# Post-attention phase: Vector and GpSimd instruction order per block, with a two-buffer FFN residual for the third layernorm

A Trainium2 kernel in raw Bass, reviewed for correctness before it was run.

## The reference

~~~python
import numpy as np
import jax
import jax.numpy as jnp
def _softmax(x, axis=-1):
    return jax.nn.softmax(x, axis=axis)
def _gelu(x):
    return jax.nn.gelu(x, approximate=True)
def _silu(x):
    return jax.nn.silu(x)
def _sigmoid(x):
    return jax.nn.sigmoid(x)
def _layernorm(x, axis=-1, eps=1e-05):
    m = jnp.mean(x, axis=axis, keepdims=True)
    v = jnp.var(x, axis=axis, keepdims=True)
    return (x - m) / jnp.sqrt(v + eps)
def _scatter_add(tgt, idx, src, axis=0):
    return tgt.at[idx].add(src)
def _segment_sum(src, seg, n):
    return jax.ops.segment_sum(src, seg, n)
kernel_name = 'mk_decoder_postln_d1_seqx_r8_ecb255'
def setup_inputs(seed: int=0):
    np.random.seed(seed)
    _w = jnp.asarray
    def _rec_inputs():
        import jax
        import jax.numpy as jnp
        _rk = jax.random.key(seed)
        x = 0.0003765 + 1 * jax.random.normal(jax.random.fold_in(_rk, 1), (8, 128, 256), jnp.float32)
        _lenS = 128 - jax.random.randint(jax.random.fold_in(_rk, 7), (8,), 0, max(1, 128 // 4) + 1, jnp.int32)
        _lenS2 = 128 - jax.random.randint(jax.random.fold_in(_rk, 8), (8,), 0, max(1, 128 // 4) + 1, jnp.int32)
        _ctx_2048P = jax.random.normal(jax.random.fold_in(_rk, 11), (8, 16, 256), jnp.float32)
        _ctx_2048c = jax.random.dirichlet(jax.random.fold_in(_rk, 511), 0.3 * jnp.ones((16,), jnp.float32), (8, 128))
        _ctx_2048t = jnp.einsum('bsk,bkd->bsd', _ctx_2048c, _ctx_2048P)
        _ctx_2048t = _ctx_2048t * jax.lax.rsqrt(jnp.mean(jnp.square(_ctx_2048t)) + 1e-12) * 0.953939
        ctx_2048 = -0.000292821 + 1.00034 * (_ctx_2048t + 0.3 * jax.random.normal(jax.random.fold_in(_rk, 611), (8, 128, 256), jnp.float32))
        return (x, ctx_2048)
    x, ctx_2048 = _rec_inputs()
    def _L0_attn_setup():
        import jax, jax.numpy as jnp
        import numpy as np
        B, S, D = (2, 256, 256)
        H, KVH, DH = (16, 4, 128)
        WIN = 128
        THETA = 10000.0
        def _rotate_half(t):
            half = t.shape[-1] // 2
            return jnp.concatenate([-t[..., half:], t[..., :half]], axis=-1)
        def _rope_tables(seq_len, head_dim, theta, dtype):
            inv_freq = 1.0 / theta ** (jnp.arange(0, head_dim, 2, dtype=jnp.float32) / head_dim)
            freqs = jnp.arange(seq_len, dtype=jnp.float32)[:, None] * inv_freq[None, :]
            cos = jnp.repeat(jnp.cos(freqs), 2, axis=-1).astype(dtype)
            sin = jnp.repeat(jnp.sin(freqs), 2, axis=-1).astype(dtype)
            return (cos[None, :, None, :], sin[None, :, None, :])
        key = jax.random.key(seed)
        ks = jax.random.split(key, 5)
        return {'x': jax.random.normal(ks[0], (B, S, D), dtype=jnp.float32), 'Wq': jax.random.normal(ks[1], (H * DH, D), dtype=jnp.float32) * 0.02, 'Wk': jax.random.normal(ks[2], (KVH * DH, D), dtype=jnp.float32) * 0.02, 'Wv': jax.random.normal(ks[3], (KVH * DH, D), dtype=jnp.float32) * 0.02, 'Wo': jax.random.normal(ks[4], (D, H * DH), dtype=jnp.float32) * 0.02}
    _L0_attn_all = _L0_attn_setup()
    _L0_attn_in = {k: v for k, v in _L0_attn_all.items() if k in ('Wq', 'Wk', 'Wv', 'Wo')}
    del _L0_attn_all
    def _L0_xattn_setup():
        import jax, jax.numpy as jnp
        import numpy as np
        key = jax.random.key(seed)
        k1, k2, k3, k4, k5 = jax.random.split(key, 5)
        B, D_MODEL, L = (2, 128, 256)
        HEAD_DIM = 8
        H = D_MODEL // HEAD_DIM
        return {'k': jax.random.normal(k1, (B, D_MODEL, L), dtype=jnp.float32), 'v': jax.random.normal(k2, (B, D_MODEL, L), dtype=jnp.float32), 'q': jax.random.normal(k3, (B, D_MODEL, L), dtype=jnp.float32), 'ssm_kernel': jax.random.normal(k4, (H, L), dtype=jnp.float32), 'D': jax.random.normal(k5, (H,), dtype=jnp.float32), 'head_dim': HEAD_DIM}
    _L0_xattn_all = _L0_xattn_setup()
    _L0_xattn_in = {k: v for k, v in _L0_xattn_all.items() if k in ('ssm_kernel', 'D')}
    del _L0_xattn_all
    def _L0_ffn_setup():
        import jax, jax.numpy as jnp
        import numpy as np
        import math
        N_EMBD = 256
        N_HEAD = 16
        HEAD_DIM = N_EMBD // N_HEAD
        B, T = (2, 256)
        key = jax.random.key(seed)
        k1, k2, k3 = jax.random.split(key, 3)
        x = jax.random.normal(k1, (B, T, N_EMBD), dtype=jnp.float32)
        W_gate = jax.random.normal(k2, (N_HEAD, N_EMBD), dtype=jnp.float32) * 0.02
        W_qkv = jax.random.normal(k3, (3 * N_EMBD, N_EMBD), dtype=jnp.float32) * 0.02
        return {'x': x, 'W_gate': W_gate, 'W_qkv': W_qkv}
    _L0_ffn_all = _L0_ffn_setup()
    _L0_ffn_in = {k: v for k, v in _L0_ffn_all.items() if k in ('W_gate', 'W_qkv')}
    del _L0_ffn_all
    return {'x': x, 'ctx_2048': ctx_2048, 'L0_attn_Wq': _L0_attn_in['Wq'], 'L0_attn_Wk': _L0_attn_in['Wk'], 'L0_attn_Wv': _L0_attn_in['Wv'], 'L0_attn_Wo': _L0_attn_in['Wo'], 'L0_xattn_ssm_kernel': _L0_xattn_in['ssm_kernel'], 'L0_xattn_D': _L0_xattn_in['D'], 'L0_ffn_W_gate': _L0_ffn_in['W_gate'], 'L0_ffn_W_qkv': _L0_ffn_in['W_qkv']}
def reference(x, ctx_2048, L0_attn_Wq, L0_attn_Wk, L0_attn_Wv, L0_attn_Wo, L0_xattn_ssm_kernel, L0_xattn_D, L0_ffn_W_gate, L0_ffn_W_qkv):
    import jax
    import jax.numpy as jnp
    def _L0_attn_ref(x, Wq, Wk, Wv, Wo):
        import jax, jax.numpy as jnp
        import numpy as np
        B, S, D = (2, 256, 256)
        H, KVH, DH = (16, 4, 128)
        WIN = 128
        THETA = 10000.0
        def _rotate_half(t):
            half = t.shape[-1] // 2
            return jnp.concatenate([-t[..., half:], t[..., :half]], axis=-1)
        def _rope_tables(seq_len, head_dim, theta, dtype):
            inv_freq = 1.0 / theta ** (jnp.arange(0, head_dim, 2, dtype=jnp.float32) / head_dim)
            freqs = jnp.arange(seq_len, dtype=jnp.float32)[:, None] * inv_freq[None, :]
            cos = jnp.repeat(jnp.cos(freqs), 2, axis=-1).astype(dtype)
            sin = jnp.repeat(jnp.sin(freqs), 2, axis=-1).astype(dtype)
            return (cos[None, :, None, :], sin[None, :, None, :])
        b, s, _ = x.shape
        q = (x @ Wq.T).reshape(b, s, H, DH)
        k = (x @ Wk.T).reshape(b, s, KVH, DH)
        v = (x @ Wv.T).reshape(b, s, KVH, DH)
        cos, sin = _rope_tables(s, DH, THETA, x.dtype)
        q = q * cos + _rotate_half(q) * sin
        k = k * cos + _rotate_half(k) * sin
        groups = H // KVH
        k = jnp.repeat(k, groups, axis=2)
        v = jnp.repeat(v, groups, axis=2)
        q = q.transpose(0, 2, 1, 3)
        k = k.transpose(0, 2, 1, 3)
        v = v.transpose(0, 2, 1, 3)
        scale = DH ** (-0.5)
        scores = jnp.einsum('bhqd,bhkd->bhqk', q, k) * scale
        iq = jnp.arange(s)[:, None]
        ik = jnp.arange(s)[None, :]
        mask = iq >= ik - WIN
        scores = jnp.where(mask[None, None, :, :], scores, jnp.float32(-jnp.inf).astype(scores.dtype))
        attn = jax.nn.softmax(scores, axis=-1)
        out = jnp.einsum('bhqk,bhkd->bhqd', attn, v)
        out = out.transpose(0, 2, 1, 3).reshape(b, s, H * DH)
        return out @ Wo.T
    def _L0_xattn_ref(k, v, q, ssm_kernel, D, head_dim):
        import jax, jax.numpy as jnp
        import numpy as np
        B, HD, L = k.shape
        H = HD // head_dim
        fft_size = 2 * L
        k_ = k.reshape(B, H, head_dim, L)
        v_ = v.reshape(B, H, head_dim, L)
        q_ = q.reshape(B, H, head_dim, L)
        kv = jnp.einsum('bhil,bhjl->bijhl', k_, v_)
        kv_f = jnp.fft.rfft(kv, n=fft_size)
        kernel_f = jnp.fft.rfft(ssm_kernel, n=fft_size)
        y = jnp.fft.irfft(kv_f * kernel_f, n=fft_size)[..., :L]
        out = y + kv * D[None, None, None, :, None]
        out = jnp.einsum('bijhl,bhil->bjhl', out, q_)
        out = jnp.transpose(out, (0, 2, 1, 3)).reshape(B, H * head_dim, L)
        return out.astype(k.dtype)
    def _L0_ffn_ref(x, W_gate, W_qkv):
        import jax, jax.numpy as jnp
        import numpy as np
        import math
        N_EMBD = 256
        N_HEAD = 16
        HEAD_DIM = N_EMBD // N_HEAD
        B, T = (2, 256)
        Bb, Tt, C = x.shape
        H, hd = (N_HEAD, HEAD_DIM)
        gating = jax.nn.softmax(x @ W_gate.T, axis=-1)
        idx = jnp.argmax(gating, axis=-1)
        indicator = jax.nn.one_hot(idx, H, dtype=gating.dtype)
        top1_val = jnp.max(gating, axis=-1, keepdims=True)
        gating_top1 = indicator * top1_val
        qkv = x @ W_qkv.T
        q, k, v = jnp.split(qkv, 3, axis=-1)
        k = k.reshape(Bb, Tt, H, hd)
        v = v.reshape(Bb, Tt, H, hd)
        k_shared = jnp.einsum('bth,bthd->btd', indicator, k)
        v_shared = jnp.einsum('bth,bthd->btd', gating_top1, v)
        q = q.reshape(Bb, Tt, H, hd).transpose(0, 2, 1, 3)
        att = jnp.einsum('bhqd,bkd->bhqk', q, k_shared) * (1.0 / math.sqrt(hd))
        causal = jnp.tril(jnp.ones((Tt, Tt), dtype=bool))
        att = jnp.where(causal[None, None, :, :], att, -jnp.inf)
        att = jax.nn.softmax(att, axis=-1)
        y = jnp.einsum('bhqk,bkd->bhqd', att, v_shared)
        y = y.transpose(0, 2, 1, 3).reshape(Bb, Tt, C)
        return y
    x = _layernorm(x + _L0_attn_ref(x, L0_attn_Wq, L0_attn_Wk, L0_attn_Wv, L0_attn_Wo), axis=-1)
    x = _layernorm(x + _L0_xattn_ref(ctx_2048, ctx_2048, x, L0_xattn_ssm_kernel, L0_xattn_D, 8), axis=-1)
    x = _layernorm(x + _L0_ffn_ref(x, L0_ffn_W_gate, L0_ffn_W_qkv), axis=-1)
    return x
_drawn_inputs = setup_inputs
def setup_inputs(seed=0):
    import zlib
    import numpy as np
    out = dict(_drawn_inputs(seed))
    spreads = {}
    factors = {'L0_attn_Wq': 8.0, 'L0_attn_Wk': 8.0, 'L0_ffn_W_gate': 7.076, 'L0_ffn_W_qkv': 7.053}
    for name, (base, spread) in spreads.items():
        noise = np.random.default_rng([zlib.crc32(name.encode()), seed]).standard_normal(out[name].shape)
        drawn = base * np.exp(spread * noise) if base else spread * noise
        out[name] = jnp.asarray(drawn.astype(out[name].dtype))
    for name, factor in factors.items():
        out[name] = (out[name] * factor).astype(out[name].dtype)
    return out
~~~

## The kernel before

This version passed the check below.

Parts that the change does not touch are left out, as marked.

~~~python
import concourse.bass as bass
from concourse import mybir
from contextlib import ExitStack
FP32 = mybir.dt.float32
BF16 = mybir.dt.bfloat16
FP32R = mybir.dt.float32r
ALU = mybir.AluOpType
ACT = mybir.ActivationFunctionType
AX = mybir.AxisListType
P = 128
NB = 8
D = 256
C = D // P
NG = 4
HG = 4
NH = NG * HG
NS = 2
BH = NB // NS
TOK = BH * P
UNITS = NG * NS
XH = 16
HD = 8
NPAIR = HD * (HD + 1) // 2
PAIR_AT = [sum(HD - e for e in range(d)) for d in range(HD)]
FH = 16
FD = 16
FB = P // FD
FC = 4
CW = FC * FD
YW = 32
EPS = 1e-5
CONV = 4
COLS = ["K", "Q0", "Q1", "Q2", "Q3", "V"]
FRONT = ["K", "Q0", "Q1", "Q2", "Q3", "V", "C0"]
BODY = ["K", "Q0", "Q1", "Q2", "Q3", "C1", "C2", "C3", "C0", "V"]
LAST = ["C1", "C2", "C3"]
ROPED = ["K", "Q0", "Q1", "Q2", "Q3"]
def decoder_kernel(nc, xt_d, x_d, wqkv_d, wo_d, toep_d, dcoef_d, ctx_d, wf_d, cos_d, sin_d, ident_d,
                   anti_d, causal_d, blocks_d, ties_d, out_d):
    ctx = ExitStack()
    with ctx:
        def sb(name, shape, dt=FP32):
            return ctx.enter_context(nc.sbuf_tensor(name, shape, dt))
        def sem(name):
            return ctx.enter_context(nc.semaphore(name))
        x_raw = sb("x_raw", [P, C, TOK])
        x_hi = sb("x_hi", [P, NS, C, TOK], FP32R)
        x_lo = sb("x_lo", [P, NS, C, TOK], FP32R)
# ... lines 49 to 71 left out
        vT = sb("vT", [P, TOK])
        v_tok = sb("v_tok", [P, 2, TOK])
        rot = sb("rot", [P, 2, TOK])
        t_cos = sb("t_cos", [P, 2, TOK])
# ... lines 76 to 82 left out
        head_lo = sb("head_lo", [P, 2, HG * P], FP32R)
        stats = sb("stats", [P, BH, 6])
        mean_var1 = sb("mean_var1", [P, NB, 2])
        rstd1 = sb("rstd1", [P, NB])
        stats_of = [sb(f"stats{n}", [P, 6]) for n in (2, 3)]
        mean_var_of = [sb(f"mean_var{n}", [P, 2]) for n in (2, 3)]
        var_eps1 = sb("var_eps1", [P, NB])
        var_eps_of = [sb(f"var_eps{n}", [P, 1]) for n in (2, 3)]
        rstd_of = [sb(f"rstd{n}", [P, 1]) for n in (2, 3)]
        half_pow = sb("half_pow", [P, BH])
        carrier = sb("carrier", [P, 1])
        prod = q_rope[:, :, :, :].rearrange("p n h t -> p n (h t)").rearrange(
            "p n (a j i) -> p n a j i", j=HD, i=HD)
        kblock = x_hi[:, :, :, :].rearrange("p j n (h k) -> p j n h k", k=P)
        wf = sb("wf", [P, C, 3 * D + FH])
        qmix = rot[:, :, 0:D]
        mixT = t_cos[:, :, 0:D]
        x2T = k_rope[:, :, 0:D]
        qf = w_hi[:, :, 0:FC * P].rearrange("p j (c t) -> p j c t", t=P)
        gate = sb("gate", [P, FH])
        gexp = sb("gexp", [P, FH])
        gneg = sb("gneg", [P, 1])
        gsum = sb("gsum", [P, 1])
        gprob = sb("gprob", [P, 1])
        gscore = sb("gscore", [P, FH])
        gbest = sb("gbest", [P, 1])
        chosen = sb("chosen", [P, FH])
        kv_masked = x_raw[:, 0, :].rearrange("p (n d h) -> p n d h", n=2, h=FH)
        kv_shared = sb("kv_shared", [P, 2, FD])
        krep = x_raw[:, 1, 0:P].rearrange("p (h d) -> p h d", d=FD)
        ksT = x_raw[:, 1, P:2 * P]
        ksT_hi = sb("ksT_hi", [P, P], FP32R)
        ksT_lo = sb("ksT_lo", [P, P], FP32R)
        vext = sb("vext", [P, NB, YW])
        yT = vT[:, :]
        yden = sb("yden", [P, FH])
        ynorm = x_raw[:, 1, 2 * P:4 * P].rearrange("p (h d) -> p h d", d=FD)
        bank = [ctx.enter_context(nc.psum_tensor(f"bank{i}", [P, 512], FP32)) for i in range(8)]
        proj_bank = [bank[0], bank[1]]
        score_bank = [bank[2], bank[3]]
        probT_bank, headT_bank = bank[4], bank[5]
        acc_bank = [bank[6], bank[7]]
        front_bank = dict(zip(FRONT, [bank[0], bank[1], bank[6], bank[7], bank[4], bank[0], bank[1]]))
        fscore_bank = [bank[4], bank[5]]
        fprobT_bank = [bank[2], bank[3]]
        mix_bank, tf_bank, kvf_bank, y_bank = bank[0], bank[1], bank[6], bank[7]
        in_xt = sem("in_xt")
        x_hi_done = sem("x_hi_done")
        x_lo_done = sem("x_lo_done")
        w_hi_done = sem("w_hi_done")
        w_lo_done = sem("w_lo_done")
        wo_hi_done = sem("wo_hi_done")
        wo_lo_done = sem("wo_lo_done")
        in_w_first = sem("in_w_first")
        in_w = sem("in_w")
        in_wo = sem("in_wo")
        in_trig = sem("in_trig")
        in_ident = sem("in_ident")
        in_toep = [sem("in_toep0"), sem("in_toep1")]
        in_skip = sem("in_skip")
        in_ctx = sem("in_ctx")
        in_x = sem("in_x")
        in_ffn = sem("in_ffn")
        mask_done = sem("mask_done")
        const_set = sem("const_set")
        toep_done = sem("toep_done")
        proj_done = sem("proj_done")
        rot_done = sem("rot_done")
        cos_done = sem("cos_done")
        sin_done = sem("sin_done")
        rope_done = sem("rope_done")
        vT_done = sem("vT_done")
        v_turned = sem("v_turned")
# ... lines 156 to 171 left out
        ln2 = [sem(f"ln2_{n}") for n in ("sum", "stats", "aggr", "eps", "rstd", "out")]
        ln3 = [sem(f"ln3_{n}") for n in ("sum", "stats", "aggr", "eps", "rstd", "out")]
        x1T_done = sem("x1T_done")
        qmix_done = sem("qmix_done")
# ... lines 176 to 213 left out
        def proj_count(u, i):
            return len(FRONT) + len(BODY) * u + i + 1
        def item_bank(i):
            return proj_bank[(len(FRONT) + i) % 2]
        def rope_count(u_next, name):
            return len(ROPED) * u_next + ROPED.index(name) + 1
        def rope_parity(j_next, name):
            return (len(ROPED) * j_next + ROPED.index(name)) % 2
        def two_back(eng, done, n, k):
            if k >= 2:
                eng.wait_ge(done, 4 * n + k - 1)
        def at_least(eng, done, n, back):
            if not (isinstance(n, int) and n < back):
                eng.wait_ge(done, n - back + 1)
        block = ctx.enter_context(nc.Block())
# ... lines 229 to 237 left out
        NEAR, FAR = range(0, HD // 2), range(HD // 2, HD)
        def pair_products(eng, b, j, distances):
# ... lines 240 to 242 left out
            for d in distances:
# ... lines 244 to 246 left out
                if d:
                    last = eng.tensor_tensor(pr[:, :, d:d + (n - 1) * (HD + 1) + 1:HD + 1],
                                             y[:, :, at:at + n], q[:, :, d:HD], ALU.mult)
            return last
        @block.sync
        def _(sp):
            def load_toep(u, j):
                if not (isinstance(u, int) and u <= 1):
                    sp.wait_ge(proj_done, proj_count(u - 2, BODY.index("C3")))
                sp.dma_start(toep[:, j, :, :], toep_d[:, bass.ds(2 * u, 2), :]).then_inc(in_toep[j], 16)
            sp.dma_start(x_raw[:, :, :], xt_d[:, 0, :, :]).then_inc(in_xt, 16)
            sp.dma_start(cos[:, :], cos_d).then_inc(in_trig, 16)
            sp.dma_start(sin[:, :], sin_d).then_inc(in_trig, 16)
# ... lines 260 to 264 left out
            sp.wait_ge(x_lo_done, 1)
            sp.dma_start(x_raw[:, :, :], xt_d[:, 1, :, :]).then_inc(in_xt, 16)
            sp.dma_start(wo_raw[:, :, :], wo_d[:, 0:HG, :]).then_inc(in_wo, 16)
            load_toep(1, 1)
# ... lines 269 to 280 left out
            for b in range(NB):
                sp.wait_ge(ln3[5], b + 1)
                sp.dma_start(out_d[b, :, :], x[:, b, :]).then_inc(stored, 16)
            sp.wait_ge(stored, 16 * NB)
        @block.tensor
        def _(pe):
            def project(j, name, out, first=False):
                col = COLS.index(name) * P
                for n, (wp, xp) in enumerate(((w_hi, x_hi), (w_hi, x_lo), (w_lo, x_hi))):
                    if first and n == 1:
                        pe.wait_ge(x_lo_done, 1)
                    if first and n == 2:
                        pe.wait_ge(w_lo_done, 1)
                    for c in range(C):
                        last = pe.matmul(out[:, :], wp[:, c, col:col + P], xp[:, j, c, :],
                                         start=(c + n == 0), stop=(c == C - 1 and n == 2))
                last.then_inc(proj_done, 1)
            def v_turn(u_next, out):
# ... lines 299 to 311 left out
            def scores(u, j, k):
                if k == 0:
                    pe.wait_ge(rope_done, len(ROPED) * (u + 1))
                if isinstance(u, int) and 4 * u + k < 2:
                    pass
                else:
# ... lines 318 to 352 left out
            def unit(v, j, has_next, has_more):
                u = 2 * v + j
                items = BODY if has_next else LAST
                def item(name):
                    if name not in items:
                        return
                    i = items.index(name)
                    bank_free(u, items, i)
# ... lines 361 to 366 left out
                    else:
                        if name == "K" and j == 0:
                            pe.wait_ge(x_lo_done, 2)
                        if name in ("K", "Q2") and j == 1:
                            pe.wait_ge(w_lo_done, 2 * v + (3 if name == "K" else 4))
                        project(1 - j, name, item_bank(i))
# ... lines 373 to 381 left out
                def values(k):
# ... lines 383 to 386 left out
                    if k:
                        pe.wait_ge(head_lo_done, t)
                    pe.matmul(headT_bank[:, :], v_tok[:, j, k * P:(k + 1) * P], probT[:, k % 2, :],
                              start=True, stop=True).then_inc(pv_done, 1)
                def output(k):
# ... lines 392 to 395 left out
                    for h in range(HG):
                        for n, (hp, wp) in enumerate(((head_hi, wo_hi), (head_hi, wo_lo),
                                                      (head_lo, wo_hi))):
                            last = pe.matmul(acc_bank[k // 2][:, (k % 2) * D:(k % 2 + 1) * D],
                                             hp[:, k % 2, h * P:(h + 1) * P], wp[:, 4 * v + h, :],
                                             start=(h + n == 0), stop=(h == HG - 1 and n == 2))
                    last.then_inc(wo_done, 1)
                if not has_next:
# ... lines 404 to 427 left out
                    output(3)
                    return
                item("K")
                turn(0)
# ... lines 432 to 456 left out
            def x1_turn(b, j):
                pe.wait_ge(ln1[4], b + 1)
                if isinstance(b, int) and b == 1:
                    pe.wait_ge(qmix_done, 1)
                else:
# ... lines 462 to 466 left out
            def mix_turn(b, j):
                pe.wait_ge(mixT_done, b + 1)
                pe.wait_ge(qmix_done, NB if isinstance(b, int) and b == NB - 1 else b + 2)
                for c in range(C):
                    last = pe.transpose(mix_bank[:, c * P:(c + 1) * P], mixT[:, j, c * P:(c + 1) * P],
# ... lines 472 to 494 left out
            def query_project(b, j):
                if isinstance(b, int) and b == 0:
                    pe.wait_ge(gate_done, 1)
                else:
# ... lines 499 to 504 left out
            def key_turn(b):
                pe.wait_ge(krep_done, b + 1)
                if isinstance(b, int) and b == 0:
                    pe.wait_ge(qf_lo_done, 1)
                pe.transpose(tf_bank[:, 0:P], krep[:, :, :].rearrange("p n d -> p (n d)"),
# ... lines 510 to 601 left out
        def _(act):
# ... lines 603 to 616 left out
            act.wait_ge(in_xt, 16)
            act.copy(x_hi[:, 0, :, :], x_raw[:, :, :]).then_inc(x_hi_done, 1)
            split_w(0, 0, None)
            split_w(0, 1, None)
# ... lines 621 to 631 left out
            def copy_v(u_next, j_next, bank_in):
                act.wait_ge(v_turned, u_next + 1)
                act.copy(v_tok[:, j_next, :], bank_in[:, :]).then_inc(v_done, 1)
            def conv_copy(j, i, h, bank_in, count):
                act.wait_ge(proj_done, count)
# ... lines 637 to 652 left out
            act.wait_ge(in_xt, 32)
            act.copy(x_hi[:, 1, :, :], x_raw[:, :, :]).then_inc(x_hi_done, 1)
            copy_vT(front_bank["V"], FRONT.index("V") + 1)
            copy_v(0, 0, front_bank["V"])
# ... lines 657 to 660 left out
            def unit(v, j, has_next, has_more):
# ... lines 662 to 681 left out
                if not has_next:
# ... lines 683 to 692 left out
                    head_copy(3)
                    return
                item("K")
                item("Q0")
# ... lines 697 to 704 left out
                item("C2")
                if j == 0 and has_more:
                    split_w(v + 1, 0, proj_count(u, BODY.index("Q1")))
                item("C3")
# ... lines 709 to 714 left out
                item("V")
                if j == 0 and has_more:
                    split_w(v + 1, 1, proj_count(u, BODY.index("V")))
                copy_v(u + 1, 1 - j, item_bank(BODY.index("V")))
# ... lines 719 to 730 left out
            def query_hi(b, j):
                act.wait_ge(qT_done, b + 1)
                queries = tf_bank[:, 0:D].rearrange("p (n t) -> p n t", t=P)
                for r in range(2):
                    own = slice(CW * r, CW * (r + 1))
                    last = act.mul(qf[own, j, r::2, :], queries[own, :, :], FD ** -0.5)
                last.then_inc(qf_hi_done, 1)
            def gate_exp(b):
# ... lines 739 to 747 left out
            def block_keys_hi(b, j):
                if isinstance(b, int) and b == 0:
                    act.wait_ge(in_ffn, 64)
                act.wait_ge(kscopy_done, b + 1)
# ... lines 752 to 814 left out
        def _(dve):
            def take_cos(u_next, j_next, name, bank_in):
                r, par = rope_count(u_next, name), rope_parity(j_next, name)
                dve.wait_ge(rot_done, r)
                if not (isinstance(r, int) and r <= 2):
                    dve.wait_ge(rope_done, r - 2)
                dve.tensor_tensor(t_cos[:, par, :].rearrange("p (b t) -> p b t", b=BH),
# ... lines 822 to 834 left out
            dve.memset(half_pow[:, :], -0.5)
            dve.memset(vext[:, :, FD + 1:YW], 0.0)
            dve.memset(vext[:, :, FD:FD + 1], 1.0).then_inc(const_set, 1)
            def split_lo(lo, raw, hi, hi_ready, count, done):
                dve.wait_ge(hi_ready, count)
# ... lines 840 to 844 left out
            def add_skip(u, j):
# ... lines 846 to 850 left out
                last.then_inc(toep_done, 1)
            split_lo(x_lo[:, 0, :, :], x_raw[:, :, :], x_hi[:, 0, :, :], x_hi_done, 1, x_lo_done)
            split_w(0, 0)
            split_w(0, 1)
# ... lines 855 to 868 left out
            def invert(u, k):
                t = 4 * u + k
                dve.wait_ge(exp_done, t + 1)
                dve.reciprocal(rden[:, k % 2, :], den[:, k % 2, :]).then_inc(rden_done, 1)
            split_lo(x_lo[:, 1, :, :], x_raw[:, :, :], x_hi[:, 1, :, :], x_hi_done, 2, x_lo_done)
            row_max(0, 0)
            row_max(0, 1)
            invert(0, 0)
            invert(0, 1)
            def unit(v, j, has_next, has_more):
# ... lines 879 to 894 left out
                def accumulate(a):
                    dve.wait_ge(wo_done, 4 * u + 2 * a + 2)
                    if a == 0:
                        dve.wait_ge(in_x, 16)
                    own = x[:, j * BH + 2 * a:j * BH + 2 * a + 2, :]
                    dve.tensor_tensor(own, acc_bank[a][:, :].rearrange("p (b n) -> p b n", b=2), own,
                                      ALU.add).then_inc(acc_done, 1)
                if not has_next:
                    first_stats(0)
                    prob_copy(0)
                    row_max(u, 2)
                    first_apply(0, 0)
                    prob_copy(1)
                    head_low(0)
# ... lines 909 to 914 left out
                    dve.wait_ge(pv_done, 4 * u + 2)
                    first_apply(1, 1)
                    head_low(1)
                    prob_copy(2)
# ... lines 919 to 922 left out
                    add_mix(0, 0)
                    norm_stats(0, ln2, 0, x[:, 0, :])
                    norm_aggr(0, ln2, 0)
                    norm_eps(0, ln2, 0)
                    accumulate(0)
                    dve.wait_ge(in_ffn, 64)
                    dve.tensor_copy(causal[:, :], causal_raw[:, :])
                    dve.tensor_copy(identb[:, :], ident[:, :]).then_inc(mask_done, 1)
                    second_apply(0, 0)
                    first_apply(2, 0)
                    head_low(3)
                    gating(0)
                    accumulate(1)
                    return
                prob_copy(0)
                cos_item("K")
# ... lines 939 to 956 left out
                invert(u, 3)
                if j == 0 and has_more:
                    split_w(v + 1, 0)
                head_low(2)
# ... lines 961 to 963 left out
                head_low(3)
                if j == 0 and has_more:
                    split_w(v + 1, 1)
                row_max(u + 1, 1)
                accumulate(1)
                invert(u + 1, 1)
            def first_stats(s):
# ... lines 971 to 979 left out
                dve.tensor_scalar(var_eps1[:, s * BH:(s + 1) * BH], mean_var1[:, s * BH:(s + 1) * BH, 1],
                                  EPS, None, ALU.add).then_inc(ln1[2], 1)
            def first_apply(b, j):
                dve.wait_ge(ln1[3], b // BH + 1 if isinstance(b, int) else NS)
                dve.tensor_scalar(x[:, b, :], x[:, b, :], mean_var1[:, b, 0:1], rstd1[:, bass.ds(b, 1)],
                                  ALU.subtract, ALU.mult).then_inc(ln1[4], 1)
            def norm_stats(n, ln, b, src):
                dve.wait_ge(ln[0], b + 1)
                dve.bn_stats(stats_of[n][:, :], src).then_inc(ln[1], 1)
            def norm_aggr(n, ln, b):
                dve.wait_ge(ln[1], b + 1)
                dve.memset(carrier[:, :], 0.0)
                dve.bn_aggr(mean_var_of[n][:, :], stats_of[n][:, :]).then_inc(ln[2], 1)
            def norm_eps(n, ln, b):
                dve.wait_ge(ln[2], b + 1)
                dve.tensor_scalar(var_eps_of[n][:, :], mean_var_of[n][:, 1:2], EPS, None, ALU.add
                                  ).then_inc(ln[3], 1)
            def norm_apply(n, ln, b, src, out):
                dve.wait_ge(ln[4], b + 1)
                dve.tensor_scalar(out, src, mean_var_of[n][:, 0:1], rstd_of[n][:, 0:1],
                                  ALU.subtract, ALU.mult).then_inc(ln[5], 1)
            def second_apply(b, j):
                norm_apply(0, ln2, b, x[:, b, :], x[:, b, :])
            def mix_sum(b, j):
                dve.wait_ge(prod_done, b + 1)
# ... lines 1005 to 1011 left out
            def mix_norm(b, j):
                add_mix(b, j)
                norm_stats(0, ln2, b, x[:, b, :])
                norm_aggr(0, ln2, b)
                norm_eps(0, ln2, b)
                second_apply(b, j)
            def gating(b):
                dve.wait_ge(gate_done, b + 1)
# ... lines 1020 to 1027 left out
                dve.wait_ge(gbest_done, b + 1)
                dve.tensor_scalar(chosen[:, :], gscore[:, :], gbest[:, 0:1], None, ALU.is_equal
                                  ).then_inc(chosen_done, 1)
            def query_lo(b, j):
                dve.wait_ge(qf_hi_done, b + 1)
                queries = tf_bank[:, 0:D].rearrange("p (n t) -> p n t", t=P)
                for r in range(2):
                    own, other = slice(CW * r, CW * (r + 1)), slice(CW * (1 - r), CW * (2 - r))
                    last = dve.scalar_tensor_tensor(qf[other, j, r::2, :], queries[own, :, :], FD ** -0.5,
                                                    qf[own, j, r::2, :].bitcast(FP32),
                                                    ALU.mult, ALU.subtract)
                last.then_inc(qf_lo_done, 1)
            def share(b):
                dve.wait_ge(chosen_done, b + 1)
                dve.wait_ge(kvf_done, b + 1)
                dve.tensor_tensor(kv_masked[:, :, :, :],
                                  kvf_bank[:, :].rearrange("p (n d h) -> p n d h", n=2, h=FH),
                                  chosen[:, :].unsqueeze(1).unsqueeze(2).to_broadcast([P, 2, FD, FH]),
                                  ALU.mult).then_inc(masked_done, 1)
                dve.wait_ge(gexp_done, b + 1)
                dve.reciprocal(gprob[:, 0:1], gsum[:, 0:1]).then_inc(gprob_done, 1)
                dve.wait_ge(masked_done, b + 1)
                dve.tensor_reduce(kv_shared[:, :, :], kv_masked[:, :, :, :], axis=AX.X, op=ALU.add).then_inc(shared_done, 1)
                dve.wait_ge(shared_done, b + 1)
                at_least(dve, ksT_done, b, 1)
                dve.tensor_copy(krep[:, :, :], kv_shared[:, 0, :].unsqueeze(1).to_broadcast([P, FB, FD])
                                ).then_inc(krep_done, 1)
                dve.wait_ge(gprob_done, b + 1)
                dve.tensor_scalar(vext[:, b, 0:FD], kv_shared[:, 1, :], gprob[:, 0:1], None, ALU.mult
                                  ).then_inc(vext_done, 1)
            def frow_max(b, c):
                dve.wait_ge(fscores_done, 4 * b + c + 1)
                dve.tensor_reduce(neg_max[:, c % 2, :],
                                  fscore_bank[c % 2][:, :].rearrange("p (h k) -> p h k", h=4),
                                  axis=AX.X, op=ALU.max, negate=True).then_inc(fmax_done, 1)
            y = kvf_bank[:, :].rearrange("p (h d) -> p h d", h=FH)
            y_flat = ynorm[:, :, :].rearrange("p h d -> p (h d)")
            def y_invert(b):
                dve.wait_ge(y_done, b + 1)
                dve.reciprocal(yden[:, :], y[:, :, FD]).then_inc(yden_done, 1)
            def y_scale(b):
                dve.wait_ge(yden_done, b + 1)
                dve.tensor_tensor(ynorm[:, :, :], y[:, :, 0:FD],
                                  yden[:, :].unsqueeze(2).to_broadcast([P, FH, FD]), ALU.mult
                                  ).then_inc(ynorm_done, 1)
            phase_a(dve, unit)
            mix_sum(1, 1)
            query_lo(0, 0)
            add_mix(1, 1)
            norm_stats(0, ln2, 1, x[:, 1, :])
            norm_aggr(0, ln2, 1)
            norm_eps(0, ln2, 1)
            share(0)
            second_apply(1, 1)
            first_apply(3, 1)
            first_stats(1)
            gating(1)
            frow_max(0, 0)
            frow_max(0, 1)
            mix_sum(2, 0)
            share(1)
            mix_norm(2, 0)
            frow_max(0, 2)
            first_apply(4, 0)
            def seq(b, j):
                frow_max(b, 3)
                if b + 1 < NB:
                    query_lo(b + 1, 1 - j)
                if b:
                    y_invert(b - 1)
                    y_scale(b - 1)
                if b + 3 < NB:
                    mix_sum(b + 3, 1 - j)
                if b + 1 < NB:
                    frow_max(b + 1, 0)
                if b:
                    norm_stats(1, ln3, b - 1, y_flat)
                if b + 2 < NB:
                    gating(b + 2)
                if b:
                    norm_aggr(1, ln3, b - 1)
                    norm_eps(1, ln3, b - 1)
                if b + 5 < NB:
                    first_apply(b + 5, 1 - j)
                if b + 1 < NB:
                    frow_max(b + 1, 1)
                if b + 2 < NB:
                    share(b + 2)
                if b + 3 < NB:
                    add_mix(b + 3, 1 - j)
                    norm_stats(0, ln2, b + 3, x[:, b + 3, :])
                if b:
                    norm_apply(1, ln3, b - 1, y_flat, x[:, b - 1, :])
                if b + 3 < NB:
                    norm_aggr(0, ln2, b + 3)
                    norm_eps(0, ln2, b + 3)
                if b + 1 < NB:
                    frow_max(b + 1, 2)
                if b + 3 < NB:
                    second_apply(b + 3, 1 - j)
            phase_b(seq)
            y_invert(NB - 1)
            y_scale(NB - 1)
            norm_stats(1, ln3, NB - 1, y_flat)
            norm_aggr(1, ln3, NB - 1)
            norm_eps(1, ln3, NB - 1)
            norm_apply(1, ln3, NB - 1, y_flat, x[:, NB - 1, :])
        @block.gpsimd
        def _(pool):
            def pairs(u_next, head, buf, distances=range(HD)):
                if not (isinstance(u_next, int) and u_next <= 1):
                    pool.wait_ge(proj_done, proj_count(u_next - 2, BODY.index("C3")))
                src = ctxT[:, :, bass.ds(head * NB, 2 * NB), :]
                for d in distances:
                    at, n = PAIR_AT[d], HD - d
                    last = pool.tensor_tensor(kv[:, buf, :, :, at:at + n], src[:, :, :, 0:n],
                                              src[:, :, :, d:HD], ALU.mult)
                if distances[-1] == HD - 1:
                    last.then_inc(kv_done, 1)
            def times_sin(u_next, j_next, name):
                r, par = rope_count(u_next, name), rope_parity(j_next, name)
                pool.wait_ge(rot_done, r)
                if not (isinstance(r, int) and r <= 2):
                    pool.wait_ge(rope_done, r - 2)
                pool.tensor_tensor(t_sin[:, par, :].rearrange("p (b t) -> p b t", b=BH),
                                   rot[:, par, :].rearrange("p (b t) -> p b t", b=BH),
                                   sin[:, :].unsqueeze(1).to_broadcast([P, BH, P]), ALU.mult
                                   ).then_inc(sin_done, 1)
            pool.wait_ge(in_trig, 32)
            for name in ROPED:
                times_sin(0, 0, name)
            pool.wait_ge(in_ctx, 16)
            pairs(0, 0, 0)
            def split_wo(g):
                pool.wait_ge(wo_hi_done, g + 1)
                heads = bass.ds(HG * g, HG)
                pool.tensor_tensor(wo_lo[:, heads, :], wo_raw[:, :, :], wo_hi[:, heads, :].bitcast(FP32),
                                   ALU.subtract).then_inc(wo_lo_done, 1)
            def normalize(u, k):
                pool.wait_ge(rden_done, 4 * u + k + 1)
                own = prob[:, k % 2, :].rearrange("p (h k) -> p h k", h=HG)
                pool.tensor_tensor(own, own, rden[:, k % 2, :].unsqueeze(2).to_broadcast([P, HG, P]),
                                   ALU.mult).then_inc(norm_done, 1)
            normalize(0, 0)
            split_wo(0)
            normalize(0, 1)
            def unit(v, j, has_next, has_more):
# ... lines 1175 to 1177 left out
                if not has_next:
                    pool.wait_ge(const_set, 1)
                    power(rstd1[:, 0:BH], var_eps1[:, 0:BH], ln1, 1)
                    pool.wait_ge(conv_done, CONV * UNITS)
                    normalize(u, 2)
                    pool.wait_ge(qmix_done, 1)
                    products(0, 0, FAR)
                    normalize(u, 3)
                    return
                sin_item("K")
                sin_item("Q0")
                sin_item("Q1")
                normalize(u, 2)
                sin_item("Q2")
                sin_item("Q3")
                pairs(u + 1, 4 * v + 2 * j + 2, 1 - j)
                normalize(u, 3)
                normalize(u + 1, 0)
                if j == 1:
                    split_wo(v + 1)
                normalize(u + 1, 1)
            def second_power(b):
                power(rstd_of[0][:, :], var_eps_of[0][:, :], ln2, b + 1)
            def products(b, j, distances):
                if distances[0] == 0:
                    pool.wait_ge(qmix_done, b + 1)
                    at_least(pool, mixT_done, b, 2)
                last = pair_products(pool, b, j, distances)
                if distances[-1] == HD - 1:
                    last.then_inc(prod_done, 1)
            def block_keys(b, j):
                mask = blocks[:, :].unsqueeze(2).to_broadcast([P, FC, P])
                pool.wait_ge(kscopy_done, b + 1)
                pool.tensor_tensor(ksT_lo[:, :], ksT[:, :], ksT_hi[:, :].bitcast(FP32), ALU.subtract
                                   ).then_inc(ks_lo_done, 1)
                pool.wait_ge(ks_lo_done, b + 1)
                pool.tensor_tensor(kblock[:, j, 1, :, :],
                                   ksT_lo[:, :].bitcast(FP32).unsqueeze(1).to_broadcast([P, FC, P]),
                                   mask, ALU.mult).then_inc(kblock_lo_done, 1)
            def add_ffn(b):
                pool.wait_ge(ynorm_done, b + 1)
                pool.wait_ge(ln2[5], b + 1)
                y_flat = ynorm[:, :, :].rearrange("p h d -> p (h d)")
                pool.tensor_tensor(y_flat, y_flat, x[:, b, :], ALU.add).then_inc(ln3[0], 1)
            def power(dst, src, ln, count):
                pool.wait_ge(ln[-3], count)
                pool.tensor_tensor(dst, src, half_pow[:, 0:dst.shape[1]], ALU.pow).then_inc(ln[-2], 1)
            phase_a(pool, unit)
            products(1, 1, NEAR)
            second_power(0)
            products(1, 1, FAR)
            products(2, 0, NEAR)
            second_power(1)
            block_keys(0, 0)
            products(2, 0, FAR)
            products(3, 1, NEAR)
            power(rstd1[:, BH:NB], var_eps1[:, BH:NB], ln1, 2)
            products(3, 1, FAR)
            second_power(2)
            block_keys(1, 1)
            def seq(b, j):
                if b:
                    add_ffn(b - 1)
                if b + 4 < NB:
                    products(b + 4, j, NEAR)
                if b:
                    power(rstd_of[1][:, :], var_eps_of[1][:, :], ln3, b)
                if b + 4 < NB:
                    products(b + 4, j, FAR)
                if b + 3 < NB:
                    second_power(b + 3)
                if b + 2 < NB:
                    block_keys(b + 2, j)
            phase_b(seq)
            add_ffn(NB - 1)
            power(rstd_of[1][:, :], var_eps_of[1][:, :], ln3, NB)
def _layouts(a):
    import numpy as np
    f = np.float32
    x = np.asarray(a["x"]).reshape(NB * P, D)
    L = {}
    L["xt"] = x.T.reshape(C, P, NS, TOK).transpose(1, 2, 0, 3)
    L["x"] = x.reshape(NB, P, D).transpose(1, 0, 2)
    wq = np.asarray(a["L0_attn_Wq"]).reshape(NG, HG * P, D)
    wk = np.asarray(a["L0_attn_Wk"]).reshape(NG, P, D)
    wv = np.asarray(a["L0_attn_Wv"]).reshape(NG, P, D)
    w = np.concatenate([wk, wq, wv], axis=1)
    L["wqkv"] = w.transpose(0, 2, 1).reshape(NG, C, P, 6 * P).transpose(2, 0, 1, 3)
    L["wo"] = np.asarray(a["L0_attn_Wo"]).T.reshape(NH, P, D).transpose(1, 0, 2)
    filt = np.asarray(a["L0_xattn_ssm_kernel"])
    padded = np.concatenate([np.zeros((XH, P - 1), f), filt], axis=1)
    L["toep"] = np.stack([padded[:, p:p + D] for p in range(P)])
    L["dcoef"] = np.broadcast_to(np.asarray(a["L0_xattn_D"])[None, :], (P, XH))
    c = np.asarray(a["ctx_2048"]).reshape(NB, XH, HD, C, P)[..., ::-1]
    L["ctx"] = c.transpose(4, 3, 1, 0, 2).reshape(P, C, XH * NB, HD)
    qkv = np.asarray(a["L0_ffn_W_qkv"])
    shared = qkv[D:].reshape(2, FH, FD, D).transpose(0, 2, 1, 3).reshape(2 * D, D)
    wf = np.concatenate([qkv[:D], shared, np.asarray(a["L0_ffn_W_gate"])], axis=0)
    L["wf"] = wf.T.reshape(C, P, 3 * D + FH).transpose(1, 0, 2)
    inv = (f(1.0) / f(10000.0) ** (np.arange(0, P, 2, dtype=f) / f(P))).astype(f)
    angle = np.repeat(np.arange(P, dtype=f)[:, None] * inv[None, :], 2, axis=1).T
    root = float(P) ** -0.25
    sign = np.where(np.arange(P) < P // 2, -1.0, 1.0)[:, None]
    L["cos"] = (np.cos(angle).astype(np.float64) * root).astype(f)
    L["sin"] = (np.sin(angle).astype(np.float64) * root * sign).astype(f)
    L["ident"] = np.eye(P, dtype=f)
    L["anti"] = np.eye(P, dtype=f)[::-1]
    L["causal"] = np.where(np.tril(np.ones((P, P))) > 0, 0.0, -1e30).astype(f)
    L["blocks"] = (np.arange(P)[:, None] % CW // FD == np.arange(FC)[None, :]).astype(f)
    L["ties"] = np.broadcast_to(np.arange(FH, 0, -1).astype(f)[None, :], (P, FH))
    return {k: np.ascontiguousarray(v) for k, v in L.items()}
def kernel(**inputs):
    import concourse.bacc as bacc
# ... lines 1291 to 1293 left out
    for name, a in _layouts(inputs).items():
        arrays[f"in_{name}"] = a
        args.append(nc.dram_tensor(f"in_{name}", a.shape, mybir.dt.from_np(a.dtype),
                                   kind="ExternalInput").ap())
    out = nc.dram_tensor("out", (NB, P, D), FP32, kind="ExternalOutput").ap()
    decoder_kernel(nc, *args, out)
    result = run_bass_kernel_spmd(nc, [arrays], core_ids=[0])
    return result.results[0]["out"]
~~~

## The change

The change reorders the per-block Vector and GpSimd work in the FFN phase so that row maxima for the score banks are issued sooner and fewer layernorm steps wait on each other. The third layernorm's final scaling is postponed by one block, so the normalized FFN result gets two buffers, the second placed in the attention value tile `v_tok`, which this phase no longer uses. The second layernorm's scaling moves to the start of the next block, and the two layernorms' stats, aggr and eps steps are interleaved. GpSimd runs its pair products, second power and key blocks first, and the third layernorm's power last.

~~~diff
--- before.py
+++ after.py
@@ -115,9 +115,9 @@
         ksT_lo = sb("ksT_lo", [P, P], FP32R)
         vext = sb("vext", [P, NB, YW])
         yT = vT[:, :]
         yden = sb("yden", [P, FH])
-        ynorm = x_raw[:, 1, 2 * P:4 * P].rearrange("p (h d) -> p h d", d=FD)
+        ynorm = [own.rearrange("p (h d) -> p h d", d=FD) for own in (x_raw[:, 1, 2 * P:4 * P], v_tok[:, 0, 0:D])]
         bank = [ctx.enter_context(nc.psum_tensor(f"bank{i}", [P, 512], FP32)) for i in range(8)]
         proj_bank = [bank[0], bank[1]]
         score_bank = [bank[2], bank[3]]
         probT_bank, headT_bank = bank[4], bank[5]
@@ -1060,15 +1060,16 @@
                 dve.tensor_reduce(neg_max[:, c % 2, :],
                                   fscore_bank[c % 2][:, :].rearrange("p (h k) -> p h k", h=4),
                                   axis=AX.X, op=ALU.max, negate=True).then_inc(fmax_done, 1)
             y = kvf_bank[:, :].rearrange("p (h d) -> p h d", h=FH)
-            y_flat = ynorm[:, :, :].rearrange("p h d -> p (h d)")
+            def y_flat(b):
+                return ynorm[b % 2][:, :, :].rearrange("p h d -> p (h d)")
             def y_invert(b):
                 dve.wait_ge(y_done, b + 1)
                 dve.reciprocal(yden[:, :], y[:, :, FD]).then_inc(yden_done, 1)
             def y_scale(b):
                 dve.wait_ge(yden_done, b + 1)
-                dve.tensor_tensor(ynorm[:, :, :], y[:, :, 0:FD],
+                dve.tensor_tensor(ynorm[b % 2][:, :, :], y[:, :, 0:FD],
                                   yden[:, :].unsqueeze(2).to_broadcast([P, FH, FD]), ALU.mult
                                   ).then_inc(ynorm_done, 1)
             phase_a(dve, unit)
             mix_sum(1, 1)
@@ -1090,49 +1091,51 @@
             frow_max(0, 2)
             first_apply(4, 0)
             def seq(b, j):
                 frow_max(b, 3)
+                if b and b + 2 < NB:
+                    second_apply(b + 2, j)
                 if b + 1 < NB:
                     query_lo(b + 1, 1 - j)
                 if b:
                     y_invert(b - 1)
                     y_scale(b - 1)
+                if b >= 2:
+                    norm_apply(1, ln3, b - 2, y_flat(b - 2), x[:, b - 2, :])
+                if b + 1 < NB:
+                    frow_max(b + 1, 0)
                 if b + 3 < NB:
                     mix_sum(b + 3, 1 - j)
                 if b + 1 < NB:
-                    frow_max(b + 1, 0)
-                if b:
-                    norm_stats(1, ln3, b - 1, y_flat)
+                    frow_max(b + 1, 1)
                 if b + 2 < NB:
                     gating(b + 2)
-                if b:
-                    norm_aggr(1, ln3, b - 1)
-                    norm_eps(1, ln3, b - 1)
-                if b + 5 < NB:
-                    first_apply(b + 5, 1 - j)
+                    share(b + 2)
                 if b + 1 < NB:
-                    frow_max(b + 1, 1)
-                if b + 2 < NB:
-                    share(b + 2)
+                    frow_max(b + 1, 2)
                 if b + 3 < NB:
                     add_mix(b + 3, 1 - j)
                     norm_stats(0, ln2, b + 3, x[:, b + 3, :])
                 if b:
-                    norm_apply(1, ln3, b - 1, y_flat, x[:, b - 1, :])
+                    norm_stats(1, ln3, b - 1, y_flat(b - 1))
                 if b + 3 < NB:
                     norm_aggr(0, ln2, b + 3)
+                if b:
+                    norm_aggr(1, ln3, b - 1)
+                if b + 3 < NB:
                     norm_eps(0, ln2, b + 3)
-                if b + 1 < NB:
-                    frow_max(b + 1, 2)
-                if b + 3 < NB:
-                    second_apply(b + 3, 1 - j)
+                if b:
+                    norm_eps(1, ln3, b - 1)
+                if b + 5 < NB:
+                    first_apply(b + 5, 1 - j)
             phase_b(seq)
             y_invert(NB - 1)
             y_scale(NB - 1)
-            norm_stats(1, ln3, NB - 1, y_flat)
+            norm_apply(1, ln3, NB - 2, y_flat(NB - 2), x[:, NB - 2, :])
+            norm_stats(1, ln3, NB - 1, y_flat(NB - 1))
             norm_aggr(1, ln3, NB - 1)
             norm_eps(1, ln3, NB - 1)
-            norm_apply(1, ln3, NB - 1, y_flat, x[:, NB - 1, :])
+            norm_apply(1, ln3, NB - 1, y_flat(NB - 1), x[:, NB - 1, :])
         @block.gpsimd
         def _(pool):
             def pairs(u_next, head, buf, distances=range(HD)):
                 if not (isinstance(u_next, int) and u_next <= 1):
@@ -1216,9 +1219,9 @@
                                    mask, ALU.mult).then_inc(kblock_lo_done, 1)
             def add_ffn(b):
                 pool.wait_ge(ynorm_done, b + 1)
                 pool.wait_ge(ln2[5], b + 1)
-                y_flat = ynorm[:, :, :].rearrange("p h d -> p (h d)")
+                y_flat = ynorm[b % 2][:, :, :].rearrange("p h d -> p (h d)")
                 pool.tensor_tensor(y_flat, y_flat, x[:, b, :], ALU.add).then_inc(ln3[0], 1)
             def power(dst, src, ln, count):
                 pool.wait_ge(ln[-3], count)
                 pool.tensor_tensor(dst, src, half_pow[:, 0:dst.shape[1]], ALU.pow).then_inc(ln[-2], 1)
@@ -1239,16 +1242,15 @@
                 if b:
                     add_ffn(b - 1)
                 if b + 4 < NB:
                     products(b + 4, j, NEAR)
-                if b:
-                    power(rstd_of[1][:, :], var_eps_of[1][:, :], ln3, b)
-                if b + 4 < NB:
                     products(b + 4, j, FAR)
                 if b + 3 < NB:
                     second_power(b + 3)
                 if b + 2 < NB:
                     block_keys(b + 2, j)
+                if b:
+                    power(rstd_of[1][:, :], var_eps_of[1][:, :], ln3, b)
             phase_b(seq)
             add_ffn(NB - 1)
             power(rstd_of[1][:, :], var_eps_of[1][:, :], ln3, NB)
 def _layouts(a):
~~~

## The check

The check is the build for the chip, then a run in the instruction-level simulator with its race detector on. The run must end, and the outputs must be finite and agree with the reference within bounds. The ways it can end:

A. it passes
B. a data race: two accesses to the same memory (SBUF, PSUM or DRAM) that nothing orders, a PSUM bank conflict among them
C. a semaphore race: a wait that different increments can meet, or an increment or clear that is not ordered with a wait and can change what the wait sees
D. deadlock or hang: instructions wait on each other for ever, whether the build finds the cycle, the simulator stops, or the run times out
E. NaN or inf turns up in an output or on the way
F. wrong values: finite, but they differ from the reference by more than the check allows
G. a read of memory that was never written or still holds another tile's data, or an access out of bounds
H. the build refuses the kernel: no space, an operand or instruction that the hardware rules do not allow, or a check of the builder such as low-precision accumulation
I. the chip stops the program with an error

## The review, before the run

The riskiest part is cross-engine progress. The Vector order changes while the PE and ScalarE orders, partly not shown, stay as they were.

**`ynorm` buffers.** `y_scale(b-1)` in `seq(b)` writes `ynorm[(b-1)%2]`. `add_ffn(b-1)` updates it after `ynorm_done`, `norm_stats` reads it after `ln3[0]`, and `norm_apply` reads it in `seq(b+1)`. The next writer of that slot is `y_scale(b+1)` in `seq(b+2)`, behind `y_invert` and its `yden_done` wait. In the tail, `y_scale(7)` overwrites block 5, which `seq(7)` has already applied. Safe.

**`v_tok[:, 0, 0:D]`.** The last attention reader is PE in unit 6, since unit 7 uses `j=1`. The first new write is `y_scale(1)`, behind `y_done >= 2` from the same PE queue. None of the aliases shown uses `v_tok`. Both views are FP32 `[P, 256]`.

**Single-buffered LN3 state.** In `seq(b)`, `norm_apply(b-2)` precedes `norm_aggr(b-1)` and `norm_eps(b-1)`, so `mean_var_of[1]` survives. It waits `ln3[4] >= b-1`, which pool's `power(..., b-1)` gives at the end of its `seq(b-1)`; this also protects `var_eps_of[1]`. `rstd_of[1]` is rewritten only after `ln3[3] >= b`, later than that apply. In the tail, counts 7 and 8 match the two last powers. `ln3[5]` reaches 8 in block order for the stores.

**LN2 state.** `second_apply` covers 0, 1 and 2 before the loop and 3 to 7 from `b=1..5`, each once. It runs before `norm_aggr(b+3)` and `norm_eps(b+3)`, so `mean_var_of[0]`, `var_eps_of[0]` and `rstd_of[0]` are not overwritten early.

**Gate and share.** `share(b+1)` still precedes `gating(b+2)`, so `gneg`, `gsum` and `chosen` keep their order.

**GpSimd progress.** The late `power` sits behind `block_keys(b+2)`, which needs `share(b+2)` from the same Vector trip. `second_power(b+3)` needs `norm_eps(b+3)`, also in that trip. `add_ffn(b)` needs `y_scale(b)` from the next. No cycle among Vector, pool and the visible PE waits.

**Moves against PE order.**
- `second_apply(b+2)` now follows `frow_max(b,3)`. A turn of block `b+2` through `tf_bank` must already wait for `query_lo(b+1)`, which followed that same maximum before. The apply is still ahead of `query_lo`, so it adds no new cycle if that turn uses `tf_bank`.
- `first_apply(b+5)` and `add_mix(b+3)` now follow `frow_max(b+1,2)`. `first_apply(b+5)` feeds `x1_turn(b+5)`. The prologue already runs `first_apply(4,0)` after `frow_max(0,2)`, so `x1_turn(4)` lies after that score. Later trips are probably alike, and both steps still precede `frow_max(b+1,3)`.
- `mix_sum(b+3)` now follows `frow_max(b+1,0)`. The prologue has `mix_sum(2, 0)` after `frow_max(0, 1)`, which suggests `mix_turn` comes later on PE.
- `gating(b+2)` now follows `frow_max(b+1,1)`. This hangs only if PE's second score of block `b+1` depends on ScalarE work queued behind `gate_exp(b+2)`. Its bank was last used by `(b,3)`, so its natural dependency is an older exp.

**PSUM.** `fscore_bank`, `kvf_bank` and `tf_bank` keep their semaphore chains. `y_scale(b-1)` still precedes `share(b+2)` on `kvf_bank`.

**Build.** `ynorm[b % 2]` needs an integer `b`. Guards such as `if b + 5 < NB` already make almost every trip different, so `phase_b` is almost certainly unrolled. All visible `ynorm` users were converted.

**Numerics.** The arithmetic is unchanged, and every buffer is written before it is read.

The place that deserves the least trust is the position of `gating(b + 2)` and `mix_sum(b + 3)` relative to the row maxima, because it rests on PE and ScalarE orders not shown.

A 74%, B 6%, C 1%, D 14%, E 1%, F 2%, G 1%, H 1%, I 0%.

Forecast: A

## The result

The version failed with a data race.

~~~text
RaceCondition: Single-core race (core 0)
WRITE(carrier) without proper synchronization with prior op WRITE(carrier) which is DVE instruction #374, but this WRITE is only synchronized with DVE instructions through #373.
Prior Instruction I-4006 : DVE Memset wait:S[ln2_stats]>=5 out=[dt.float32@carrier_set:[[1, 128], [1, 1]]] mode=Const constant=0 
Current Instruction I-4009 : DVE Memset wait:S[ln3_stats]>=1 out=[dt.float32@carrier_set:[[1, 128], [1, 1]]] mode=Const constant=0 
~~~

## The repair

A later version passed the same check. Against the failing version:

~~~diff
--- before.py
+++ after.py
@@ -84,19 +84,19 @@
         stats = sb("stats", [P, BH, 6])
         mean_var1 = sb("mean_var1", [P, NB, 2])
         rstd1 = sb("rstd1", [P, NB])
         stats_of = [sb(f"stats{n}", [P, 6]) for n in (2, 3)]
         mean_var_of = [sb(f"mean_var{n}", [P, 2]) for n in (2, 3)]
         var_eps1 = sb("var_eps1", [P, NB])
         var_eps_of = [sb(f"var_eps{n}", [P, 1]) for n in (2, 3)]
         rstd_of = [sb(f"rstd{n}", [P, 1]) for n in (2, 3)]
         half_pow = sb("half_pow", [P, BH])
-        carrier = sb("carrier", [P, 1])
+        carrier = sb("carrier", [P, 2])
         prod = q_rope[:, :, :, :].rearrange("p n h t -> p n (h t)").rearrange(
             "p n (a j i) -> p n a j i", j=HD, i=HD)
         kblock = x_hi[:, :, :, :].rearrange("p j n (h k) -> p j n h k", k=P)
         wf = sb("wf", [P, C, 3 * D + FH])
         qmix = rot[:, :, 0:D]
         mixT = t_cos[:, :, 0:D]
         x2T = k_rope[:, :, 0:D]
         qf = w_hi[:, :, 0:FC * P].rearrange("p j (c t) -> p j c t", t=P)
         gate = sb("gate", [P, FH])
@@ -982,19 +982,19 @@
             def first_apply(b, j):
                 dve.wait_ge(ln1[3], b // BH + 1 if isinstance(b, int) else NS)
                 dve.tensor_scalar(x[:, b, :], x[:, b, :], mean_var1[:, b, 0:1], rstd1[:, bass.ds(b, 1)],
                                   ALU.subtract, ALU.mult).then_inc(ln1[4], 1)
             def norm_stats(n, ln, b, src):
                 dve.wait_ge(ln[0], b + 1)
                 dve.bn_stats(stats_of[n][:, :], src).then_inc(ln[1], 1)
             def norm_aggr(n, ln, b):
                 dve.wait_ge(ln[1], b + 1)
-                dve.memset(carrier[:, :], 0.0)
+                dve.memset(carrier[:, n:n + 1], 0.0)
                 dve.bn_aggr(mean_var_of[n][:, :], stats_of[n][:, :]).then_inc(ln[2], 1)
             def norm_eps(n, ln, b):
                 dve.wait_ge(ln[2], b + 1)
                 dve.tensor_scalar(var_eps_of[n][:, :], mean_var_of[n][:, 1:2], EPS, None, ALU.add
                                   ).then_inc(ln[3], 1)
             def norm_apply(n, ln, b, src, out):
                 dve.wait_ge(ln[4], b + 1)
                 dve.tensor_scalar(out, src, mean_var_of[n][:, 0:1], rstd_of[n][:, 0:1],
                                   ALU.subtract, ALU.mult).then_inc(ln[5], 1)
~~~

## Which parts matter

Each of these was run through the same check:

- only the part of the repair at lines 93 to 93 (from `carrier = sb("carrier", [P, 1])`) of the failing version: failed with a data race, as before
- only the part of the repair at lines 991 to 991 (from `dve.memset(carrier[:, :], 0.0)`) of the failing version: was refused by the build ("IndexError: slice (Some(1), Some(2), None) for dimension 1 is out of range [0, 1] for [128, 1] /   line 1130, in _: phase_b(seq) /   line 237, in phase_b: seq(b, b % 2)")

## Why

**The fault.** `norm_aggr` is shared by both layernorms. Its result goes to `mean_var_of[n]`, but before that it writes one scratch column that does not depend on `n`: `dve.memset(carrier[:, :], 0.0)`, with `carrier = sb("carrier", [P, 1])`. The simulator shows the wait on the memset itself: `DVE Memset wait:S[ln2_stats]>=5`.

The memset carries no increment. The `bn_aggr` after it does, through `.then_inc(ln[2], 1)`, and the only printed wait on that semaphore is in `norm_eps`: `dve.wait_ge(ln[2], b + 1)`. Two memsets of `carrier` are therefore ordered for the race detector when the first layernorm's `norm_eps` stands between them.

The old `seq` kept each pair together. `norm_aggr(1, ln3, b - 1)` was followed at once by `norm_eps(1, ln3, b - 1)`. Later in the trip came `norm_aggr(0, ln2, b + 3)` and `norm_eps(0, ln2, b + 3)`.

The change interleaves the two chains. Vector now issues `norm_aggr(0, ...)`, `norm_aggr(1, ...)`, `norm_eps(0, ...)`, `norm_eps(1, ...)`. The second memset comes before the wait on the first layernorm's aggregate.

**The message.** At `b = 0` the guard `if b:` skips the ln3 step, so the first trip with both is `b = 1`.
- `norm_aggr(0, ln2, 4)` waits for `ln2_stats` at 5 and writes `carrier`. This is the prior instruction.
- `norm_aggr(1, ln3, 0)` waits for `ln3_stats` at 1 and writes `carrier`. This is the current instruction.

The increment that brings `ln3_stats` to 1 comes from `norm_stats(1, ln3, b - 1, y_flat(b - 1))`. In code order that `bn_stats` stands directly before the first memset. This fits "only synchronized with DVE instructions through #373" while the prior write is #374. By the guards, trips `b = 1` to `4` contain the pattern. The later trips run only the ln3 half.

**The repair.** `carrier` becomes `[P, 2]`, and `norm_aggr` writes `carrier[:, n:n + 1]`. Each layernorm then has its own column. Two writes to one column are separated by that layernorm's own `norm_eps`, which waits for a `bn_aggr` that comes after the earlier memset.

Both lines are needed, as the part runs show. With only the wider allocation, `carrier[:, :]` still covers both columns, and the race was reported as before. With only the new slice, `n = 1` falls outside a one-column tensor, and the build refused it with an `IndexError`.

The repair removes the shared write itself, so it is a real cure of the reported conflict. No visible line reads `carrier`, and both memsets store 0.0, so nothing printed suggests that an output was at risk.

**What has nothing to do with it.** The two `ynorm` buffers, the use of `v_tok`, the postponed `norm_apply`, the moved `second_apply` and the GpSimd order all remain in the passing version.

Moving `norm_eps(0, ln2, b + 3)` back before `norm_aggr(1, ln3, b - 1)` should also restore the ordering, at the cost of the interleaving (not run).

**Not settled.** The evidence does not show why the memset is there. That it serves as an instruction for the wait to sit on is an inference from its name and the tool's line. Whether the failing version's output values were right is not shown.

## On a chip

Probably no harm: both writes come from the Vector engine and store the same 0.0 in `carrier`, and no printed line reads it, so either order leaves the same bytes. This rests on the code as printed; no run on a chip is shown.

## The review in hindsight

The miss lies in the two paragraphs on layernorm state. The review says that `norm_apply(b-2)` precedes `norm_aggr(b-1)` and `norm_eps(b-1)`, "so `mean_var_of[1]` survives", and later that "`mean_var_of[0]`, `var_eps_of[0]` and `rstd_of[0]` are not overwritten early". Both statements hold. They check each layernorm against itself and take for granted that `n` separates everything the helpers write.

The printed body of `norm_aggr` shows otherwise: `dve.memset(carrier[:, :], 0.0)` has no `n`, and the allocation is a single `[P, 1]`. The diff puts the call for layernorm 0 and the call for layernorm 1 next to each other, with both `norm_eps` calls after them. Listing every output of the helper, then asking which wait stands between the two memsets, would have found none that covers the first: the second waits only on `ln3_stats`, whose `bn_stats` precedes the first memset.

The review named the interleaving nowhere as a risk. It put its doubt on `gating(b + 2)` and `mix_sum(b + 3)` against the PE order, and called cross-engine progress the riskiest part, while the conflict was between two Vector instructions. B received 6%.

## What to carry to other kernels

When two chains built from one helper are interleaved, list every tensor that the helper writes, scratch included, and check that each is indexed by chain or that a wait that covers the earlier write, or an explicit drain, stands between the calls. Program order on one engine was not accepted by the race detector as ordering two writes, even of the same constant. An order that came only from a later step's wait, as `norm_eps` gave here, is lost when that step moves behind the second write and no other wait covers the first. When a scratch tensor is split, change the allocation and the access together.
